# Masked multi-head attention and adjacency layer, each with residual LayerNorm

A Trainium2 kernel in Tile, and a series of changes to it. Each change is traced through the code, then its result is given.

`fast` handles the 64 batch elements as 32 pairs; each steady window overlaps the V, Q and K products of the next pair with the attention of the current pair and the output, adjacency and second-layer products of the pair behind. Matrix products run on PE into four `mm` and four `at` PSUM slots; most use operands cut into high, low and difference parts, whose tiles come from small rings freed by `near` and `far`. DVE cuts operands and adds residuals, Activation evacuates PSUM, takes exponentials and applies the norms, and callbacks queued by `later` are written out by the `tick` at which they fall due. Tile dependencies and slot releases order the engines, and `manual_schedule` fixes the written order on the engines it names. At the end a count of partitions in range decides whether `general` recomputes everything.

## The reference

~~~python
import numpy as np
import jax
import jax.numpy as jnp
def _softmax(x, axis=-1):
    return jax.nn.softmax(x, axis=axis)
def _gelu(x):
    return jax.nn.gelu(x, approximate=True)
def _silu(x):
    return jax.nn.silu(x)
def _sigmoid(x):
    return jax.nn.sigmoid(x)
def _layernorm(x, axis=-1, eps=1e-5):
    m = jnp.mean(x, axis=axis, keepdims=True)
    v = jnp.var(x, axis=axis, keepdims=True)
    return (x - m) / jnp.sqrt(v + eps)
def _scatter_add(tgt, idx, src, axis=0):
    return tgt.at[idx].add(src)
def _segment_sum(src, seg, n):
    return jax.ops.segment_sum(src, seg, n)
kernel_name = 'mk_adj_resnorm_d2_adj_512_afa544'
def setup_inputs(seed: int = 0):
    np.random.seed(seed)
    _w = jnp.asarray
    def _rec_inputs():
        import jax
        import jax.numpy as jnp
        _gk = jax.random.key(seed)
        x = -0.0002928 + 1 * jax.random.normal(jax.random.fold_in(_gk, 1), (64, 256, 512), jnp.float32)
        _a = jax.random.bernoulli(jax.random.fold_in(_gk, 2), 0.125, (256, 256))
        _af = _a.astype(jnp.float32)
        adj = _af
        return x, adj
    x, adj = _rec_inputs()
    def _L0_gnn_setup():
        import jax, jax.numpy as jnp
        import numpy as np
        B, N, D, H = (4, 2048, 512, 8)
        HD = D // H
        key = jax.random.key(seed)
        ks = jax.random.split(key, 10)
        x = jax.random.normal(ks[0], (B, N, D), dtype=jnp.float32)
        adj = (jax.random.uniform(ks[1], (N, N)) < 0.1).astype(jnp.float32)
        s = 1.0 / np.sqrt(D)
        Wq = jax.random.normal(ks[2], (D, D), dtype=jnp.float32) * s
        Wk = jax.random.normal(ks[3], (D, D), dtype=jnp.float32) * s
        Wv = jax.random.normal(ks[4], (D, D), dtype=jnp.float32) * s
        Wo = jax.random.normal(ks[5], (D, D), dtype=jnp.float32) * s
        bq = jnp.zeros((D,), jnp.float32)
        bk = jnp.zeros((D,), jnp.float32)
        bv = jnp.zeros((D,), jnp.float32)
        bo = jnp.zeros((D,), jnp.float32)
        return {'x': x, 'adj': adj, 'Wq': Wq, 'bq': bq, 'Wk': Wk, 'bk': bk, 'Wv': Wv, 'bv': bv, 'Wo': Wo, 'bo': bo}
    _L0_gnn_all = _L0_gnn_setup()
    _L0_gnn_in = {k: v for k, v in _L0_gnn_all.items() if k in ('Wq', 'bq', 'Wk', 'bk', 'Wv', 'bv', 'Wo', 'bo', )}
    del _L0_gnn_all
    def _L1_gnn_setup():
        import jax, jax.numpy as jnp
        import numpy as np
        B, N, D, O = (8, 4096, 512, 512)
        key = jax.random.key(seed)
        k1, k2, k3, k4 = jax.random.split(key, 4)
        x = jax.random.normal(k1, (B, N, D), dtype=jnp.float32)
        adj = jax.random.uniform(k2, (N, N), dtype=jnp.float32)
        weight = jax.random.normal(k3, (D, O), dtype=jnp.float32) * 0.02
        bias = jax.random.normal(k4, (O,), dtype=jnp.float32) * 0.02
        return {'x': x, 'adj': adj, 'weight': weight, 'bias': bias}
    _L1_gnn_all = _L1_gnn_setup()
    _L1_gnn_in = {k: v for k, v in _L1_gnn_all.items() if k in ('weight', 'bias', )}
    del _L1_gnn_all
    return {
        "x": x,
        "adj": adj,
        "L0_gnn_Wq": _L0_gnn_in["Wq"],
        "L0_gnn_bq": _L0_gnn_in["bq"],
        "L0_gnn_Wk": _L0_gnn_in["Wk"],
        "L0_gnn_bk": _L0_gnn_in["bk"],
        "L0_gnn_Wv": _L0_gnn_in["Wv"],
        "L0_gnn_bv": _L0_gnn_in["bv"],
        "L0_gnn_Wo": _L0_gnn_in["Wo"],
        "L0_gnn_bo": _L0_gnn_in["bo"],
        "L1_gnn_weight": _L1_gnn_in["weight"],
        "L1_gnn_bias": _L1_gnn_in["bias"],
    }
def reference(x, adj, L0_gnn_Wq, L0_gnn_bq, L0_gnn_Wk, L0_gnn_bk, L0_gnn_Wv, L0_gnn_bv, L0_gnn_Wo, L0_gnn_bo, L1_gnn_weight, L1_gnn_bias):
    import jax
    import jax.numpy as jnp
    def _L0_gnn_ref(x, adj, Wq, bq, Wk, bk, Wv, bv, Wo, bo):
        import jax, jax.numpy as jnp
        import numpy as np
        B, N, D, H = (4, 2048, 512, 8)
        HD = D // H
        b, n, d = x.shape
        q = (x @ Wq + bq).reshape(b, n, H, HD)
        k = (x @ Wk + bk).reshape(b, n, H, HD)
        v = (x @ Wv + bv).reshape(b, n, H, HD)
        scores = jnp.einsum('bqhd,bkhd->bhqk', q, k) / jnp.sqrt(jnp.float32(HD))
        scores = scores + (1.0 - adj)[None, None, :, :] * -1000000000.0
        attn = jax.nn.softmax(scores, axis=-1)
        out = jnp.einsum('bhqk,bkhd->bqhd', attn, v).reshape(b, n, d)
        return out @ Wo + bo
    def _L1_gnn_ref(x, adj, weight, bias):
        import jax, jax.numpy as jnp
        import numpy as np
        B, N, D, O = (8, 4096, 512, 512)
        y = jnp.einsum('nm,bmd->bnd', adj, x)
        out = jnp.einsum('bnd,do->bno', y, weight) + bias
        return out
    x = _layernorm(x + _L0_gnn_ref(x, adj, L0_gnn_Wq, L0_gnn_bq, L0_gnn_Wk, L0_gnn_bk, L0_gnn_Wv, L0_gnn_bv, L0_gnn_Wo, L0_gnn_bo), axis=-1)
    x = _layernorm(x + _L1_gnn_ref(x, adj, L1_gnn_weight, L1_gnn_bias), axis=-1)
    return x
~~~

## The kernel

This version passes the check below.

~~~python
import math
from contextlib import ExitStack
import concourse.bass as bass
import concourse.tile as tile
from concourse import mybir
from concourse.masks import make_identity
F32 = mybir.dt.float32
F32R = mybir.dt.float32r
I32 = mybir.dt.int32
AF = mybir.ActivationFunctionType
OP = mybir.AluOpType
AX = mybir.AxisListType
P = 128
H = 8
EPS = 1e-5
FINE = 4096.0
MASKED = -1000000000.0
RANGE = 1e15
def tile_adj_resnorm(tc, x, adj, wq, bq, wk, bk, wv, bv, wo, bo, w1, b1, out):
    good = fast(tc, x, adj, wq, bq, wk, bk, wv, bv, wo, bo, w1, b1, out)
    with tc.If(good < P):
        general(tc, x, adj, wq, bq, wk, bk, wv, bv, wo, bo, w1, b1, out)
def fast(tc, x, adj, wq, bq, wk, bk, wv, bv, wo, bo, w1, b1, out):
    nc = tc.nc
    B, N, D = x.shape
    HD = D // H
    DC = D // P
    NC = N // P
    NP = B // 2
    HF = D // 2
    assert B % 2 == 0 and B > 2 and D == 512 and N == 256 and HD == 64
    qscale = 1.0 / math.sqrt(HD)
    xc = x.rearrange("(t b) (c p) d -> t b c p d", b=2, p=P)
    xb = x.rearrange("(t b) (m i) (d q j) -> t d q i (b m) j", b=2, i=32, d=DC, q=4)
    xr = x.rearrange("(t b) (c p) d -> t p b c d", b=2, p=P)
    outr = out.rearrange("(t b) (c p) d -> t b p c d", b=2, p=P)
    ctx = ExitStack()
    pool = lambda name, bufs, **kw: ctx.enter_context(tc.tile_pool(name=name, bufs=bufs, **kw))
    cpool = pool("consts", 1)
    xpool = pool("xp", 1)
    stage = pool("stage", 4)
    parts = pool("parts", 4)
    chunks = pool("chunks", 3)
    differences = pool("differences", 4)
    wring = pool("wr", 6)
    scratch = pool("scratch", 1, space=bass.MemoryType.DRAM)
    rpool = pool("rp", 2)
    one = pool("one", 1)
    qk = pool("qk", 3)
    four = pool("four", 4)
    small = pool("small", 2)
    ps_at = pool("ps_at", 4, space=bass.MemoryType.PSUM)
    ps_mm = pool("ps_mm", 4, space=bass.MemoryType.PSUM)
    XC, R, XF, XG, XL, XD, Q, K, V, E, SM, O, HL, Y, ST, CP, CUT = ({} for _ in range(17))
    def load_x(p, i):
        if p < NP:
            t = XC[p, i] = stage.tile([P, D], F32, name="x")
            for q in range(4):
                nc.sync.dma_start(t[q * 32:(q + 1) * 32].rearrange("i (m j) -> i m j", j=32), xb[p, i, q])
    def load_r(p):
        if p < NP:
            t = rpool.tile([P, 2, NC, D], F32, name="r")
            nc.sync.dma_start(t, xr[p])
            R[p] = [t[:, b] for b in range(2)]
    ones = cpool.tile([P, 32], F32, name="ones")
    nc.gpsimd.memset(ones, 1.0)
    for i in range(4):
        t = XC[0, i] = four.tile([P, D], F32, name="v")
        nc.sync.dma_start(t, xc[0, i // 2, i % 2])
    ident = one.tile([P, P], F32, name="zc")
    make_identity(nc, ident)
    def by_partition(b, name):
        t = cpool.tile([P, DC], F32, name=name)
        nc.sync.dma_start(t, b.rearrange("(c p) -> p c", p=P))
        return t
    def on_all(b, name):
        t = cpool.tile([P, D], F32, name=name)
        nc.sync.dma_start(t, b.partition_broadcast(P))
        return t
    SOURCE = dict(v=wv, q=wq, k=wk, o=wo, l=w1)
    WP, SCRATCH, RAW = {}, {}, {}
    STREAM = [(name, p, i) for w in range(1, NP - 1) for name, p in
              (("o", w - 1), ("v", w + 1), ("q", w + 1), ("k", w + 1),
               *([("l", w - 1)] if w < NP - 2 else [("o", w), ("l", w - 1)])) for i in range(3)]
    def load_w(n=1):
        for _ in range(n):
            if STREAM:
                name, p, i = STREAM.pop(0)
                t = wring.tile([P, DC, D], F32R, name="wr")
                nc.gpsimd.dma_start(t, SCRATCH[name, i])
                WP[name, p, i] = t
    def raw_weight(name, tiles, queue):
        for i in range(3):
            SCRATCH[name, i] = scratch.tile([P, DC, D], F32, name=f"{name}{i}")
        n = DC // len(tiles)
        for i, t in enumerate(tiles):
            for k in range(n):
                RAW[name, i * n + k] = t[:, k]
            w = SOURCE[name][i * n * P:(i + 1) * n * P]
            if name == "o":
                for a in range(n):
                    queue.dma_start(t[:, a], w.rearrange("(h a i) e -> a h i e", h=4, a=2)[a])
            else:
                queue.dma_start(t, w.rearrange("(c p) e -> p c e", p=P))
    def split_w(name, k):
        high, low, diff = (parts.tile([P, D], F32R, name=n) for n in ("high", "low", "diff"))
        cut = one.tile([P, D], F32, name="cut")
        cut_low(RAW[name, k], cut, low)
        difference(RAW[name, k], low, diff)
        nc.scalar.activation(high, cut, AF.Copy)
        nc.scalar.activation(low, low.bitcast(F32), AF.Copy, scale=FINE)
        nc.scalar.activation(diff, diff.bitcast(F32), AF.Copy, scale=-1 / FINE)
        for i, part in enumerate((high, low, diff)):
            nc.sync.dma_start(SCRATCH[name, i][:, k], part.bitcast(F32))
    LOADS = [(1 + n // 4, n % 4) for n in range(4 * NP - 4)]
    def load_next():
        if LOADS:
            load_x(*LOADS.pop(0))
    def cut_low(a, cut, low):
        nc.vector.tensor_scalar(cut.bitcast(I32), a.bitcast(I32), -int(FINE), None, op0=OP.bitwise_and)
        nc.vector.tensor_tensor(low, a, cut, op=OP.subtract)
    def difference(a, low, diff):
        nc.vector.scalar_tensor_tensor(diff, low.bitcast(F32), -(FINE + 1), a, op0=OP.mult, op1=OP.add)
    raw_weight("v", [four.tile([P, 2, D], F32, name="o") for _ in range(2)], nc.scalar)
    nc.scalar.activation(small.tile([P, 1], F32, name="table"), ones[:, 0:1], AF.Exp)
    whole = lambda: [rpool.tile([P, DC, D], F32, name="r")]
    raw_weight("q", whole(), nc.sync)
    bq_s, bk_s = by_partition(bq, "bq"), by_partition(bk, "bk")
    raw_weight("k", whole(), nc.sync)
    adj_s = one.tile([P, NC, N], F32, name="sm")
    nc.sync.dma_start(adj_s, adj.rearrange("(c p) m -> p c m", p=P))
    for _ in range(4):
        load_next()
    bv_s = cpool.tile([P, DC], F32, name="bv")
    for d in range(DC):
        nc.sync.dma_start(bv_s[:, d:d + 1], bv.rearrange("(g h a i u) -> g a h i u", h=4, a=2, i=32, u=1)[d // 2, d % 2])
    bo_s, b1_s = on_all(bo, "bo"), on_all(b1, "b1")
    power = cpool.tile([P, 4], F32, name="power")
    nc.gpsimd.memset(power, -0.5)
    adjT = cpool.tile([P, NC, N], F32R, name="adjT")
    mask = adjT.bitcast(F32)
    acc = cpool.tile([P, N // 32], F32, name="acc")
    def adj_t():
        pt = ps_mm.tile([P, NC, N], F32, name="mm")
        for mc in range(NC):
            for c in range(NC):
                nc.tensor.transpose(pt[:, mc, c * P:(c + 1) * P], adj_s[:, c, mc * P:(mc + 1) * P], ident)
        nc.vector.tensor_copy(adjT, pt)
        square = one.tile([P, NC, N], F32, name="vc")
        nc.vector.tensor_tensor(square, adj_s, adj_s, op=OP.mult)
        nc.vector.tensor_tensor(square, square, adj_s, op=OP.not_equal)
        nc.vector.memset(acc, 0.0)
        nc.vector.tensor_reduce(acc[:, 0:1], square, AX.XY, OP.max)
        nc.vector.tensor_scalar(acc, acc, RANGE * RANGE, None, op0=OP.mult)
    def bv_wo():
        wide = one.tile([P, DC, P], F32, name="vc")
        nc.vector.tensor_copy(wide, bv_s[:, :, None].to_broadcast([P, DC, P]))
        pm = ps_mm.tile([P, D], F32, name="mm")
        for d in range(DC):
            nc.tensor.matmul(pm, wide[:, d, :], RAW["o", d], start=d == 0, stop=d == DC - 1)
        nc.vector.tensor_tensor(bo_s, bo_s, pm, op=OP.add)
    due = []
    def later(n, f, *args):
        due.append([n, f, args])
    def tick():
        for d in due:
            d[0] -= 1
        ready = [d for d in due if d[0] <= 0]
        due[:] = [d for d in due if d[0] > 0]
        for _, f, args in ready:
            f(*args)
    BANKS = {}
    def x_t(p, i):
        xs = XC.pop((p, i))
        if p == 0:
            pt = ps_mm.tile([P, DC, P], F32, name="mm")
            if i == 0:
                for d in range(DC):
                    if d % 2 == 0:
                        t = qk.tile([P, 2, D], F32, name="kT")
                    XF[p, d] = t[:, d % 2]
            for d in range(DC):
                nc.tensor.transpose(pt[:, d, :], xs[:, d * P:(d + 1) * P], ident)
            for d in range(DC):
                to = XF[p, d][:, i * P:(i + 1) * P]
                if d % 2:
                    nc.scalar.activation(to, pt[:, d], AF.Copy)
                else:
                    nc.vector.tensor_copy(to, pt[:, d])
        else:
            if p > 1:
                XF[p, i] = xpool.tile([P, D], F32, name="xT")
                XC[p, i] = xs
            elif i % 2 == 0:
                t = four.tile([P, 2, D], F32, name="o")
                XF[p, i], XF[p, i + 1] = t[:, 0], t[:, 1]
            nc.vector.transpose(XF[p, i], xs)
            if p == 1:
                load_next()
    def x_parts(p, k):
        XG[p, k], XL[p, k] = (parts.tile([P, D], F32R, name=n) for n in ("high", "low"))
        cut_low(XF[p, k], XC[p, k], XL[p, k])
        later(1, x_high, p, k)
    def x_diff(p, k):
        XD[p, k] = parts.tile([P, D], F32R, name="diff")
        difference(XF.pop((p, k)), XL[p, k], XD[p, k])
    def x_high(p, k):
        nc.scalar.activation(XG[p, k], XC.pop((p, k)), AF.Copy)
        load_next()
    def chunk_parts(name, p, j):
        a = (O if name == "o" else Y)[p, j // 2][:, j % 2].rearrange("p k i -> p (k i)")
        cut = one.tile([P, D], F32, name="cut")
        high, low = (chunks.tile([P, D], F32R, name=n) for n in ("chigh", "clow"))
        diff = differences.tile([P, D], F32R, name="cdiff")
        cut_low(a, cut, low)
        difference(a, low, diff)
        CP[name, p, j] = high, low, diff
        CUT[name, p, j] = cut
        later(1, chunk_high, name, p, j)
    def chunk_high(*chunk):
        if chunk in CUT:
            nc.scalar.activation(CP[chunk][0], CUT.pop(chunk), AF.Copy)
    def operands(name, p, j, i, k):
        if (name, p, i) in WP:
            w = WP[name, p, i][:, k]
            rows = CP[name, p, j][i][:, k * P:(k + 1) * P] if name in "ol" else (XG, XL, XD)[i][p, k]
        else:
            w, rows = RAW[name, k], XF[p, k]
        if name in "vqk":
            return (rows[:, j * P:(j + 1) * P], w) if name == "v" else (w[:, j * P:(j + 1) * P], rows)
        return rows, w
    def part_product(pm, name, p, j, i):
        begins = (name, p, 1) in WP
        for k in range(DC):
            nc.tensor.matmul(pm, *operands(name, p, j, i, k), start=k == 0 and i == begins, stop=k == DC - 1,
                             skip_group_check=True)
    def near(name, p, j):
        chunk_high(name, p, j)
        pm = BANKS[name, p, j] = ps_mm.tile([P, D], F32, name="mm")
        if (name, p, 1) in WP:
            part_product(pm, name, p, j, 1)
        part_product(pm, name, p, j, 0)
        if (name, p, 1) in WP:
            nc.scalar.activation(pm, pm, AF.Copy, scale=1 + 1 / FINE)
    def far(name, p, j):
        pm = BANKS.pop((name, p, j))
        if (name, p, 2) in WP:
            part_product(pm, name, p, j, 2)
        b, c = divmod(j, 2)
        if name in "ol":
            r = R[p][b][:, c]
            if p < NP - 2:
                if j == 0:
                    ST[p, name] = small.tile([P, 4], F32, name="sums")
                nc.vector.scalar_tensor_tensor(r, pm, 1.0, r, op0=OP.mult, op1=OP.add, accum_out=ST[p, name][:, j:j + 1])
                if j == 3:
                    norm(p, name)
            else:
                nc.vector.tensor_tensor(r, r, pm, op=OP.add)
                norm_tile(p, name, j)
        elif name == "v":
            if c == 0:
                V[p, b] = four.tile([P, NC, D], F32, name="v")
            nc.scalar.activation(V[p, b][:, c], pm, AF.Copy)
        else:
            T, bias = (K, bk_s) if name == "k" else (Q, bq_s)
            if c == 0:
                T[p, b] = qk.tile([P, 2, 2, N], F32, name=name + "T")
            nc.scalar.activation(T[p, b][:, c].rearrange("p b i -> p (b i)"), pm, AF.Identity, bias=bias[:, j:j + 1])
    UNITS = [(g, b) for g in range(2) for b in range(2)]
    def scores(p, u):
        g, b = UNITS[u]
        for kc in range(NC):
            sc = [ps_at.tile([P, 2, N], F32, name="at") for s in range(2)]
            for a in range(2):
                for s in range(2):
                    r = slice(s * HD, (s + 1) * HD)
                    nc.tensor.matmul(sc[s][:, a, :], K[p, g][r, a, b, kc * P:(kc + 1) * P], Q[p, g][r, a, b, :],
                                     start=True, stop=True)
            e = E[p, u, kc] = one.tile([P, 2, 2, N], F32, name=f"e{kc}")
            for s in range(2):
                nc.scalar.activation(e[:, s], sc[s], AF.Exp, scale=qscale)
            later(1 + kc, masked, p, u, kc)
    def masked(p, u, kc):
        e = E[p, u, kc].rearrange("p s a n -> p (s a) n")
        nc.vector.tensor_tensor(e, e, mask[:, kc:kc + 1, :].to_broadcast([P, 4, N]), op=OP.mult)
        if kc:
            later(1, summed, p, u)
    def summed(p, u):
        sm = SM[p, u] = one.tile([P, 2, 2, N], F32, name="sm")
        nc.vector.tensor_tensor(sm, E[p, u, 0], E[p, u, 1], op=OP.add)
    def values(p, u):
        g, b = UNITS[u]
        if g == 0:
            O[p, b] = four.tile([P, NC, DC, P], F32, name="o")
        while (p, u) not in SM:
            tick()
        e = [E.pop((p, u, kc)) for kc in range(NC)]
        sm = SM.pop((p, u))
        at = ps_at.tile([P, 2, N], F32, name="at")
        for h in range(4):
            nc.tensor.matmul(at[h * 32:(h + 1) * 32, 0, :], ones, sm[:, h % 2, h // 2, :], start=True, stop=True)
        zc = one.tile([P, N], F32, name="zc")
        nc.scalar.activation(zc, at[:, 0, :], AF.Copy)
        at = ps_at.tile([P, 2, N], F32, name="at")
        for a in range(2):
            for kc in range(NC):
                for h in range(4):
                    col = g * HF + h * HD + a * 32
                    nc.tensor.matmul(at[h * 32:(h + 1) * 32, a, :], V[p, b][:, kc, col:col + 32],
                                     e[kc][:, h % 2, h // 2, :], start=kc == 0, stop=kc == NC - 1)
        vc = one.tile([P, 2, N], F32, name="vc")
        nc.scalar.activation(vc, at, AF.Copy)
        divided(p, u, vc, zc)
    def divided(p, u, vc, zc):
        g, b = UNITS[u]
        z = one.tile([P, N], F32, name="z")
        nc.vector.transpose(z, zc)
        z1 = z.rearrange("p (j k) -> p j k", k=32)[:, :, 0]
        rz = small.tile([P, N // 32], F32, name="rz")
        nc.vector.reciprocal(rz, z1)
        rs = one.tile([P, N], F32, name="zc")
        nc.vector.transpose(rs, rz[:, :, None].to_broadcast([P, N // 32, 32]))
        nc.vector.tensor_tensor(O[p, b][:, :, 2 * g:2 * g + 2].rearrange("p c a i -> p a c i"),
                                vc.rearrange("p a (c i) -> p a c i", c=NC),
                                rs.rearrange("p (c i) -> p c i", c=NC)[:, None].to_broadcast([P, 2, NC, P]), op=OP.mult)
        seen = small.tile([P, N // 32], F32, name="seen")
        nc.gpsimd.tensor_tensor(seen, rz, z1, op=OP.add)
        nc.gpsimd.tensor_tensor(acc, acc, seen, op=OP.add)
    def biased(p, b, bias):
        nc.vector.tensor_tensor(R[p][b], R[p][b], bias[:, None, :].to_broadcast([P, NC, D]), op=OP.add)
    def with_bo(p, b):
        biased(p, b, bo_s)
    def norm(p, name):
        mean = small.tile([P, 4], F32, name="mean")
        nc.vector.tensor_scalar(mean, ST.pop((p, name)), -1 / D, None, op0=OP.mult)
        squares = small.tile([P, 4], F32, name="squares")
        for j in range(4):
            later(1 + j // 2, squared, p, j, mean, squares)
        later(2, inverse_roots, p, name, mean, squares)
    def squared(p, j, mean, squares):
        waste = one.tile([P, D], mybir.dt.bfloat16, name="z")
        nc.scalar.activation(waste, R[p][j // 2][:, j % 2], AF.Square, bias=mean[:, j:j + 1], accum_out=squares[:, j:j + 1])
    def inverse_roots(p, name, mean, squares):
        nc.vector.tensor_scalar(squares, squares, 1 / D, EPS, op0=OP.mult, op1=OP.add)
        rstd = small.tile([P, 4], F32, name="rstd")
        nc.gpsimd.tensor_tensor(rstd, squares, power, op=OP.pow)
        later(1, less_of, p, name, 0, mean, rstd)
    def norm_tile(p, name, j):
        st = small.tile([P, nc.vector.BN_STATS_DIM], F32, name="st")
        nc.vector.bn_stats(st, R[p][j // 2][:, j % 2])
        mv = small.tile([P, nc.vector.BN_AGGR_DIM], F32, name="mv")
        nc.vector.bn_aggr(mv, st)
        ve = small.tile([P, 1], F32, name="ve")
        nc.vector.tensor_scalar(ve, mv[:, 1:2], EPS, None, op0=OP.add)
        rstd = small.tile([P, 1], F32, name="rstd1")
        nc.gpsimd.tensor_tensor(rstd, ve, power[:, 0:1], op=OP.pow)
        mean = small.tile([P, 1], F32, name="mean1")
        nc.vector.tensor_scalar(mean, mv[:, 0:1], -1.0, None, op0=OP.mult)
        later(1, less_of, p, name, j, mean, rstd)
    def less_of(p, name, j, mean, rstd):
        n = rstd.shape[1]
        less = small.tile([P, n], F32, name=f"less{n}")
        nc.vector.tensor_tensor(less, mean, rstd, op=OP.mult)
        for i in range(n):
            later(1 + i // 2, normed, p, name == "l", j + i, rstd[:, i:i + 1], less[:, i:i + 1])
    def normed(p, layer, j, rstd, less):
        b, c = divmod(j, 2)
        r = R[p][b][:, c]
        nc.scalar.activation(r, r, AF.Identity, scale=rstd, bias=less)
        if layer and p >= NP - 2:
            nc.sync.dma_start(outr[p, b, :, c], r)
        elif layer and c:
            nc.sync.dma_start(outr[p, b], R[p][b])
        if layer and j == 3:
            R.pop(p)
            if p + 2 < NP - 1:
                load_r(p + 2)
        if layer == 0 and c and (b == 0 or p >= NP - 2):
            for half in range(2):
                later(1 + half, halves, p, b, half)
    def halves(p, b, half):
        if p < NP - 2 or b == 0:
            hl = one.tile([P, 2, NC, HF], F32R, name=f"hl{half}")
        else:
            hl = qk.tile([P, 2, NC, HF], F32R, name=("qT", "kT")[half])
        HL[p, b, half] = hl
        r = R[p][b][:, :, half * HF:(half + 1) * HF]
        nc.scalar.activation(hl[:, 0], r, AF.Copy)
        nc.vector.tensor_tensor(hl[:, 1], r, hl[:, 0].bitcast(F32), op=OP.subtract)
    def adj_x(p, i):
        b, half = divmod(i, 2)
        if half == 0:
            Y[p, b] = four.tile([P, NC, DC, P], F32, name="o")
        while (p, b, half) not in HL:
            tick()
        hl = HL.pop((p, b, half))
        pm = ps_mm.tile([P, 2, N], F32, name="mm")
        for j in range(2):
            for mc in range(NC):
                for i in range(2):
                    nc.tensor.matmul(pm[:, j, :], hl[:, i, mc, j * P:(j + 1) * P], adjT[:, mc, :],
                                     start=mc == 0 and i == 0, stop=mc == NC - 1 and i == 1)
        nc.scalar.activation(Y[p, b][:, :, 2 * half:2 * half + 2].rearrange("p c j i -> p j c i"), pm.rearrange("p j (c i) -> p j c i", c=NC), AF.Copy)
        if half:
            later(1, biased, p, b, b1_s)
        if p < NP - 2 and b == 0:
            later(1, halves, p, 1, half)
    LAGGED = []
    def caught_up(n=0):
        while len(LAGGED) > n:
            name, p, j = LAGGED.pop(0)
            far(name, p, j)
            if j == 3 and (name, p, 2) in WP:
                load_w()
    def block(name, p, j):
        near(name, p, j)
        if j == 3 and (name, p, 0) in WP:
            load_w(2)
        LAGGED.append((name, p, j))
        caught_up(2 if (name, p, 0) in WP else 0)
    def between(w):
        ahead, behind = w + 1, w - 1
        b = lambda name: [(block, name, behind if name in "ol" else ahead, j) for j in range(4)]
        v, q, k, o, l = (b(n) for n in "vqkol")
        c = lambda name, p: [(chunk_parts, name, p, j) for j in range(4)]
        y = [(adj_x, behind, i) for i in range(4)]
        bo_steps = [(with_bo, w, b) for b in range(2)]
        x_steps = [(x_t, w + 2, i) for i in range(4) if w + 2 < NP]
        x1 = [[s for f in (x_t, x_parts) for s in [(f, w + 2, i)] if w + 2 < NP] for i in range(4)]
        x2 = [[(x_diff, w + 2, i)] if w + 2 < NP else [] for i in range(4)]
        slot, f1 = [None], [(caught_up, 1)]
        f0 = [(caught_up,)]
        split = lambda name: [(split_w, name, i) for i in range(4)]
        mixed = lambda m, n: [s for pair in zip(m, n) for s in pair]
        halves_tiles = lambda: [one.tile([P, 2, D], F32, name=f"hl{i}") for i in range(2)]
        if w == -1:
            return [(x_t, 0, i) for i in range(4)] + mixed(v, split("v")) + mixed(q, split("q")) + [(adj_t,)] + \
                mixed(k, x_steps)
        if w == 0:
            raw_weight("o", halves_tiles(), nc.sync)
            PENDING[:] = [s for m, n in zip(x1, x2) for s in m + n]
            return slot + mixed(v, split("k")) + slot + q[:3] + split("o") + [(bv_wo,), (load_w, 3)] + \
                [(lambda: raw_weight("l", halves_tiles(), nc.sync),)] + slot + q[3:] + k[:2] + split("l") + \
                [(load_r, 0)] + slot + k[2:] + bo_steps + c("o", w)[:2] + \
                [(load_w, 3), (load_r, 1)]
        co, cl = c("o", behind), c("l", behind)
        seq = slot + co[2:3] + o[:1] + f1 + co[3:] + o[1:2] + PENDING[:6] + o[2:] + PENDING[6:] + f1 + slot + f0 + v + q[:1] + slot + q[1:2] + f1 + \
            y[:1] + f0 + y[1:2] + q[2:3] + (cl[:2] if w < NP - 2 else []) + y[2:3] + f0 + y[3:] + q[3:] + \
            (cl[2:3] if w < NP - 2 else []) + k[:1] + bo_steps + slot + k[1:2]
        PENDING[:] = x1[3] + x2[3]
        if w == NP - 2:
            co = c("o", w)
            return seq + k[2:3] + co[:1] + k[3:] + co[1:2] + [(block, "o", w, 0)] + cl[:1] + [(block, "o", w, 1)] + cl[1:2]
        seq += k[2:] + x1[0] + l[:1] + f1 + x2[0] + x1[1] + x2[1] + l[1:2] + cl[3:] + \
            l[2:3] + c("o", w)[:1] + x1[2] + x2[2] + l[3:] + f1 + c("o", w)[1:2]
        return seq
    PENDING = []
    def slot(before, unit):
        if before[0] >= 0:
            values(*before)
        scores(*unit)
    def steps(seq, units):
        for step in seq:
            if step is None:
                before = units.pop(0)
                step = slot, before, units[0]
            f, *args = step
            f(*args)
            if f in (block, slot, adj_x, values, split_w):
                tick()
    def window(w):
        steps(between(w), [(w - 1, 3)] + [(w, u) for u in range(4)])
    def last_window():
        p, q = NP - 2, NP - 1
        for name, r in (("o", p), ("l", p - 1)):
            for i in range(3):
                for to in range(r + 1, NP):
                    WP[name, to, i] = WP[name, r, i]
        def rows_of_q():
            R[q] = [four.tile([P, NC, D], F32, name="v") for b in range(2)]
            for b in range(2):
                nc.sync.dma_start(R[q][b], xr[q][:, b])
        pairs = {"r": p - 1, "p": p, "q": q}
        def some(what):
            for word in what.split():
                if word == "slot":
                    yield None
                elif word == "f":
                    yield (caught_up,)
                elif word[0] == "y":
                    yield from ((caught_up,), *((adj_x, pairs[word[1]], 2 * int(word[2]) + i) for i in range(2)))
                else:
                    yield chunk_parts if word[0] == "c" else block, word[-3], pairs[word[-2]], int(word[-1])
        bo_steps = [(with_bo, q, b) for b in range(2)]
        seq = [None, (rows_of_q,), *some("lr0 cop2 lr1 cop3 op2 clr2 op3 clr3 f slot yp0 lr2 yp1"), *bo_steps,
               *some("slot coq0 lr3 coq1 oq0 clp0 oq1 clp1 f slot lp0 clp2 lp1 clp3 yq0"), (values, q, 3),
               *some("lp2 coq2 lp3 coq3 oq2 clq0 oq3 f clq1 lq0 lq1 yq1 clq2 clq3 lq2 lq3 f")]
        steps(seq, [(p, 3), (q, 0), (q, 2), (q, 1), (q, 3)])
        while due:
            tick()
    with tc.manual_schedule(engines={mybir.EngineType.PE, mybir.EngineType.DVE}):
        window(-1)
    with tc.manual_schedule(engines={mybir.EngineType.PE}):
        window(0)
    with tc.manual_schedule(engines={mybir.EngineType.PE, mybir.EngineType.Activation, mybir.EngineType.DVE}):
        for w in range(1, NP - 1):
            window(w)
    with tc.manual_schedule(engines={mybir.EngineType.PE}):
        last_window()
    good = one.tile([P, N // 32], F32, name="good")
    nc.vector.tensor_scalar(good, acc, RANGE, None, op0=OP.is_le)
    least = one.tile([P, 1], F32, name="least")
    nc.vector.tensor_reduce(least, good, AX.X, OP.min)
    count = ps_mm.tile([P, 1], F32, name="mm")
    nc.tensor.matmul(count[0:32], ones, least, start=True, stop=True)
    n_good = one.tile([1, 1], mybir.dt.int32, name="n_good")
    nc.vector.tensor_copy(n_good, count[0:1])
    got = nc.values_load(n_good[0:1, 0:1], min_val=0, max_val=P,
                         skip_runtime_bounds_check_because="it counts partitions")
    ctx.close()
    return got
def general(tc, x, adj, wq, bq, wk, bk, wv, bv, wo, bo, w1, b1, out):
    nc = tc.nc
    B, N, D = x.shape
    DC, NC, G, HG = D // P, N // P, 2, H // 2
    xr = x.rearrange("b (c p) d -> b p c d", p=P)
    outr = out.rearrange("b (c p) d -> b p c d", p=P)
    with ExitStack() as ctx:
        cpool = ctx.enter_context(tc.tile_pool(name="g_consts", bufs=1))
        work = ctx.enter_context(tc.tile_pool(name="g_work", bufs=1))
        small = ctx.enter_context(tc.tile_pool(name="g_small", bufs=2))
        ps_sc = ctx.enter_context(tc.tile_pool(name="g_sc", bufs=1, space=bass.MemoryType.PSUM))
        ps_mm = ctx.enter_context(tc.tile_pool(name="g_mm", bufs=2, space=bass.MemoryType.PSUM))
        ident = cpool.tile([P, P], F32, name="g_ident")
        make_identity(nc, ident)
        def weights(w, name):
            t = cpool.tile([P, DC, D], F32, name=name)
            nc.sync.dma_start(t, w.rearrange("(c p) e -> p c e", p=P))
            return t
        def on_all(b, name):
            t = cpool.tile([P, D], F32, name=name)
            nc.sync.dma_start(t, b.partition_broadcast(P))
            return t
        def by_partition(b, name):
            t = cpool.tile([P, DC], F32, name=name)
            nc.sync.dma_start(t, b.rearrange("(c p) -> p c", p=P))
            return t
        wq_s, wk_s, wv_s = weights(wq, "g_wq"), weights(wk, "g_wk"), weights(wv, "g_wv")
        wo_s, w1_s = weights(wo, "g_wo"), weights(w1, "g_w1")
        bq_s, bk_s = by_partition(bq, "g_bq"), by_partition(bk, "g_bk")
        bv_s, bo_s, b1_s = on_all(bv, "g_bv"), on_all(bo, "g_bo"), on_all(b1, "g_b1")
        adj_s = cpool.tile([P, NC, N], F32, name="g_adj")
        nc.sync.dma_start(adj_s, adj.rearrange("(c p) m -> p c m", p=P))
        mask = cpool.tile([P, NC, N], F32, name="g_mask")
        nc.vector.tensor_scalar(mask, adj_s, -1.0, 1.0, op0=OP.mult, op1=OP.add)
        nc.vector.tensor_scalar(mask, mask, MASKED, None, op0=OP.mult)
        adjT = cpool.tile([P, NC, N], F32, name="g_adjT")
        pt = ps_mm.tile([P, NC, N], F32, name="g_mm")
        for mc in range(NC):
            for c in range(NC):
                nc.tensor.transpose(pt[:, mc, c * P:(c + 1) * P], adj_s[:, c, mc * P:(mc + 1) * P], ident)
        nc.vector.tensor_copy(adjT, pt)
        power = cpool.tile([P, 1], F32, name="g_power")
        nc.gpsimd.memset(power, -0.5)
        def flipped(to, rows, c):
            pt = ps_mm.tile([P, DC, P], F32, name="g_mm")
            for d in range(DC):
                nc.tensor.transpose(pt[:, d, :], rows[:, c, d * P:(d + 1) * P], ident)
            nc.vector.tensor_copy(to[:, :, c * P:(c + 1) * P], pt)
        def product(left, right, n):
            pm = ps_mm.tile([P, n], F32, name="g_mm")
            for d in range(DC):
                nc.tensor.matmul(pm, left(d), right(d), start=d == 0, stop=d == DC - 1)
            return pm
        def layer_norm(y, res, pm):
            nc.vector.tensor_tensor(y, pm, res, op=OP.add)
            st = small.tile([P, nc.vector.BN_STATS_DIM], F32, name="g_st")
            nc.vector.bn_stats(st, y)
            mv = small.tile([P, nc.vector.BN_AGGR_DIM], F32, name="g_mv")
            nc.vector.bn_aggr(mv, st)
            ve = small.tile([P, 1], F32, name="g_ve")
            nc.vector.tensor_scalar(ve, mv[:, 1:2], EPS, None, op0=OP.add)
            rstd = small.tile([P, 1], F32, name="g_rstd")
            nc.gpsimd.tensor_tensor(rstd, ve, power, op=OP.pow)
            nc.vector.tensor_scalar(y, y, mv[:, 0:1], rstd, op0=OP.subtract, op1=OP.mult)
        with tc.For_i(0, B, 1) as i:
            X = work.tile([P, NC, D], F32, name="g_x")
            nc.sync.dma_start(X, xr[bass.ds(i, 1)].rearrange("o p c d -> p (o c) d"))
            XT = work.tile([P, DC, N], F32, name="g_xT")
            for c in range(NC):
                flipped(XT, X, c)
            QT = work.tile([P, DC, N], F32, name="g_qT")
            KT = work.tile([P, DC, N], F32, name="g_kT")
            for w, b, to in ((wq_s, bq_s, QT), (wk_s, bk_s, KT)):
                for c in range(DC):
                    pm = product(lambda d: w[:, d, c * P:(c + 1) * P], lambda d: XT[:, d, :], N)
                    nc.vector.tensor_scalar(to[:, c, :], pm, b[:, c:c + 1], None, op0=OP.add)
            nc.vector.tensor_scalar(QT, QT, 1.0 / math.sqrt(D // H), None, op0=OP.mult)
            V = work.tile([P, NC, D], F32, name="g_v")
            for c in range(NC):
                pm = product(lambda d: XT[:, d, c * P:(c + 1) * P], lambda d: wv_s[:, d, :], D)
                nc.vector.tensor_tensor(V[:, c, :], pm, bv_s, op=OP.add)
                nc.vector.tensor_tensor(X[:, c, :], X[:, c, :], bo_s, op=OP.add)
            O = work.tile([P, NC, D], F32, name="g_o")
            for c in range(NC):
                for g in range(G):
                    sc = ps_sc.tile([P, 2, HG // 2, N], F32, name="g_sc")
                    for a in range(HG // 2):
                        for s in range(2):
                            r = slice(s * 64, (s + 1) * 64)
                            nc.tensor.matmul(sc[:, s, a, :], QT[r, g * 2 + a, c * P:(c + 1) * P],
                                             KT[r, g * 2 + a, :], start=True, stop=True)
                    e = work.tile([P, HG, N], F32, name="g_e")
                    nc.vector.tensor_tensor(e, sc.rearrange("p s a n -> p (s a) n"),
                                            mask[:, c:c + 1, :].to_broadcast([P, HG, N]), op=OP.add)
                    top = small.tile([P, HG], F32, name="g_top")
                    nc.vector.tensor_reduce(top, e, AX.X, OP.max, negate=True)
                    total = small.tile([P, HG], F32, name="g_total")
                    for j in range(HG):
                        nc.scalar.activation(e[:, j, :], e[:, j, :], AF.Exp, bias=top[:, j:j + 1],
                                             accum_out=total[:, j:j + 1])
                    rs = small.tile([P, HG], F32, name="g_rs")
                    nc.vector.reciprocal(rs, total)
                    eT = work.tile([P, NC, HG, P], F32, name="g_eT")
                    for kc in range(NC):
                        pt = ps_mm.tile([P, HG, P], F32, name="g_mm")
                        for j in range(HG):
                            nc.tensor.transpose(pt[:, j, :], e[:, j, kc * P:(kc + 1) * P], ident)
                        nc.vector.tensor_copy(eT[:, kc], pt)
                    pv = ps_mm.tile([P, HG, 64], F32, name="g_mm")
                    for j in range(HG):
                        h = g * HG + 2 * (j % 2) + j // 2
                        for kc in range(NC):
                            nc.tensor.matmul(pv[:, j, :], eT[:, kc, j, :], V[:, kc, h * 64:(h + 1) * 64],
                                             start=kc == 0, stop=kc == NC - 1)
                    for j in range(HG):
                        h = g * HG + 2 * (j % 2) + j // 2
                        nc.vector.tensor_scalar(O[:, c, h * 64:(h + 1) * 64], pv[:, j, :], rs[:, j:j + 1], None,
                                                op0=OP.mult)
            for c in range(NC):
                flipped(XT, O, c)
            for c in range(NC):
                pm = product(lambda d: XT[:, d, c * P:(c + 1) * P], lambda d: wo_s[:, d, :], D)
                layer_norm(X[:, c, :], X[:, c, :], pm)
            for d in range(DC):
                pm = ps_mm.tile([P, N], F32, name="g_mm")
                for mc in range(NC):
                    nc.tensor.matmul(pm, X[:, mc, d * P:(d + 1) * P], adjT[:, mc, :], start=mc == 0,
                                     stop=mc == NC - 1)
                nc.vector.tensor_copy(QT[:, d, :], pm)
            for c in range(NC):
                nc.vector.tensor_tensor(X[:, c, :], X[:, c, :], b1_s, op=OP.add)
                pm = product(lambda d: QT[:, d, c * P:(c + 1) * P], lambda d: w1_s[:, d, :], D)
                layer_norm(V[:, c, :], X[:, c, :], pm)
            nc.sync.dma_start(outr[bass.ds(i, 1)].rearrange("o p c d -> p (o c) d"), V)
_INS = ['x', 'adj', 'L0_gnn_Wq', 'L0_gnn_bq', 'L0_gnn_Wk', 'L0_gnn_bk', 'L0_gnn_Wv', 'L0_gnn_bv',
        'L0_gnn_Wo', 'L0_gnn_bo', 'L1_gnn_weight', 'L1_gnn_bias']
_OUTS = [((64, 256, 512), 'float32')]
def kernel(**inputs):
    import numpy as _np
    import concourse.bacc as _bacc
    import concourse.tile as _tile
    from concourse import mybir as _mybir
    from concourse.bass_utils import run_bass_kernel_spmd as _run
    nc = _bacc.Bacc("TRN2", target_bir_lowering=False, num_devices=1)
    arrays, args = {}, []
    for name in _INS:
        a = _np.ascontiguousarray(inputs[name])
        arrays[f"in_{name}_dram"] = a
        args.append(nc.dram_tensor(f"in_{name}_dram", a.shape, _mybir.dt.from_np(a.dtype), kind="ExternalInput").ap())
    for i, (shape, dtype) in enumerate(_OUTS):
        dt = _mybir.dt.from_np(_np.dtype(dtype))
        args.append(nc.dram_tensor(f"out_{i}_dram", shape, dt, kind="ExternalOutput").ap())
    with _tile.TileContext(nc) as tc:
        tile_adj_resnorm(tc, *args)
    r = _run(nc, [arrays], core_ids=[0])
    got = tuple(r.results[0][f"out_{i}_dram"] for i in range(len(_OUTS)))
    return got[0]
~~~

## The check

Each version is built for the chip and then run in the instruction-level simulator with its race detector on. The run must end, and the outputs must be finite and agree with the reference within bounds. A version can fail by a data race (a PSUM bank conflict among them), a semaphore race, a deadlock, NaN or inf, wrong values, a read of memory that it has not written, or a refusal by the build. The simulator fills memory that was never written with NaN and refuses most reads of bytes that still belong to an earlier tile. Tile gives a tile its slot at its first write; tiles of one tag take their slots in the order in which the code first writes them, while other ready work may be reordered; a deadlock over slots is found when the kernel is built.

## Change 1, to the kernel above

~~~diff
--- before.py
+++ after.py
@@ -506,7 +506,7 @@
     with tc.manual_schedule(engines={mybir.EngineType.PE, mybir.EngineType.Activation, mybir.EngineType.DVE}):
         for w in range(1, NP - 1):
             window(w)
-    with tc.manual_schedule(engines={mybir.EngineType.PE}):
+    with tc.manual_schedule(engines={mybir.EngineType.PE, mybir.EngineType.Activation}):
         last_window()
     good = one.tile([P, N // 32], F32, name="good")
     nc.vector.tensor_scalar(good, acc, RANGE, None, op0=OP.is_le)
~~~

Activation joins PE in the manual schedule around `last_window`, so its instructions there are issued in the order written while DVE stays free. Two things are to be checked: whether every Activation instruction of `last_window` waits only on work that needs no later Activation instruction, and whether each `chunk_high` is written early enough to free the single `cut` slot for the next `chunk_parts`.

`near` ends with a scale that waits on its own block's matmuls, whose chunk got its `chunk_high` in an earlier tick or at the head of `near`. `normed` reads `less` from an earlier tick. Further waits pass through DVE. `waste` shares tag `"z"` with `divided`: the last two `squared` of `norm(p - 1, "l")` fall in the tick of the slot after `clp1`, so they follow that slot's transpose into `z`, which needs `zc`, copied by Activation earlier in the slot, and the `z` slot that the first two `squared` leave. `adj_x` copies into `Y`, one of four `"o"` slots, freed by `chunk_parts` reads written before it. DVE is unordered, so its other ready work does not queue behind a stalled chunk.

In `seq` a ticking step separates the chunks, as in `cop2 lr1 cop3 op2`, and that tick writes `chunk_high` before the next `cut`. Only `clq2 clq3` are adjacent, and `near` for `lq2` starts with `chunk_high(name, p, j)`, ahead of its matmuls. Each `chunk_high` finds a `chigh` slot: at most one earlier chunk is unread then, against three slots.

Verdict: it passes the check.

Result: the version passed the check.

## Change 2, to the kernel above

~~~diff
--- before.py
+++ after.py
@@ -170,6 +170,8 @@
         for _, f, args in ready:
             f(*args)
     BANKS = {}
+    DEEP = [("l", NP - 3, 1), ("l", NP - 3, 3)] + [(n, p, j) for n in "ol" for p in (NP - 2, NP - 1) for j in (1, 3)]
+    DEEP.remove(("o", NP - 2, 1))
     def x_t(p, i):
         xs = XC.pop((p, i))
         if p == 0:
@@ -210,8 +212,11 @@
     def chunk_parts(name, p, j):
         a = (O if name == "o" else Y)[p, j // 2][:, j % 2].rearrange("p k i -> p (k i)")
         cut = one.tile([P, D], F32, name="cut")
-        high, low = (chunks.tile([P, D], F32R, name=n) for n in ("chigh", "clow"))
-        diff = differences.tile([P, D], F32R, name="cdiff")
+        if (name, p, j) in DEEP:
+            high, low, diff = (parts.tile([P, D], F32R, name=n) for n in ("high", "low", "diff"))
+        else:
+            high, low = (chunks.tile([P, D], F32R, name=n) for n in ("chigh", "clow"))
+            diff = differences.tile([P, D], F32R, name="cdiff")
         cut_low(a, cut, low)
         difference(a, low, diff)
         CP[name, p, j] = high, low, diff
@@ -493,9 +498,9 @@
                 else:
                     yield chunk_parts if word[0] == "c" else block, word[-3], pairs[word[-2]], int(word[-1])
         bo_steps = [(with_bo, q, b) for b in range(2)]
-        seq = [None, (rows_of_q,), *some("lr0 cop2 lr1 cop3 op2 clr2 op3 clr3 f slot yp0 lr2 yp1"), *bo_steps,
-               *some("slot coq0 lr3 coq1 oq0 clp0 oq1 clp1 f slot lp0 clp2 lp1 clp3 yq0"), (values, q, 3),
-               *some("lp2 coq2 lp3 coq3 oq2 clq0 oq3 f clq1 lq0 lq1 yq1 clq2 clq3 lq2 lq3 f")]
+        seq = [None, (rows_of_q,), *some("cop2 cop3 lr0 clr2 lr1 clr3 op2 op3 f slot yp0 lr2 yp1"), *bo_steps,
+               *some("slot coq0 coq1 lr3 clp0 clp1 oq0 oq1 f clp2 clp3 slot lp0 lp1 yq0"), (values, q, 3),
+               *some("coq2 coq3 lp2 lp3 clq0 clq1 oq2 oq3 f lq0 lq1 yq1 clq2 clq3 lq2 lq3 f")]
         steps(seq, [(p, 3), (q, 0), (q, 2), (q, 1), (q, 3)])
         while due:
             tick()
~~~

Chunks listed in `DEEP` take their three tiles from `parts` instead of `chunks` and `differences`, and `last_window` prepares most chunks in adjacent pairs ahead of the blocks. Two things are to be checked: whether the four slots each of `high`, `low` and `diff` are released by earlier readers before each `DEEP` chunk needs one, and whether `chunk_high` frees the single `cut` between paired `chunk_parts`.

Nine `DEEP` chunks are written in the order `cl[1:2]`, `cop3`, `clr3`, `coq1`, `clp1`, `clp3`, `coq3`, `clq1`, `clq3`. Before them the `x` parts of pair `NP - 1` hold all four slots until `k[3]` has run `near` and `far`. `cl[1:2]` follows `(block, "o", w, 1)`, whose `caught_up(2)` issues that `far`; the first four chunks take these slots. `clp1` needs `lr1` and the `far` in `op3`'s block; `clp3` needs `op3` and `f`; `coq3` needs `lr3` and the `far` in `oq1`'s block; `clq1` needs `oq1` and `f`; `clq3` needs `lp1` and `yq0`'s `caught_up`. Every releaser is written earlier.

`cop3` needs the one `cut` that `chunk_high` of `cop2` reads, and no tick lies between them. `last_window` fixes only PE, so Activation issues that copy once `cut` and a `chigh` slot are ready. The slot's third-last user has had its block: `("o", NP - 2, 0)` before `cop2`, `lr0` before `coq0`, `op2` before `clp0`, `lr2` before `clp2`, `oq0` before `coq2`, `lp0` before `clq0`, `lp2` before `clq2`.

Verdict: it passes the check.

Result: the version passed the check.

## Change 3, on top of change 2

~~~diff
--- before.py
+++ after.py
@@ -212,11 +212,8 @@
     def chunk_parts(name, p, j):
         a = (O if name == "o" else Y)[p, j // 2][:, j % 2].rearrange("p k i -> p (k i)")
         cut = one.tile([P, D], F32, name="cut")
-        if (name, p, j) in DEEP:
-            high, low, diff = (parts.tile([P, D], F32R, name=n) for n in ("high", "low", "diff"))
-        else:
-            high, low = (chunks.tile([P, D], F32R, name=n) for n in ("chigh", "clow"))
-            diff = differences.tile([P, D], F32R, name="cdiff")
+        high, low = (chunks.tile([P, D], F32R, name=n) for n in ("chigh", "clow"))
+        diff = differences.tile([P, D], F32R, name="cdiff")
         cut_low(a, cut, low)
         difference(a, low, diff)
         CP[name, p, j] = high, low, diff
~~~

Every chunk again takes its tiles from `chunks` and `differences`, while the paired order in `last_window` stays. Two things are to be checked: whether each `chigh`, `clow` and `cdiff` slot that a chunk waits for is released by a block that PE can reach without that chunk, and whether the single `cut` passes from chunk to chunk without waiting on a later one.

`near` frees `chigh` and `clow`, three slots each; `far`, delayed two blocks by `LAGGED`, frees `cdiff`, four slots. When `cop2` is written, `cl[:2]` hold two `clow`, and `("o", p, 0)`, `("o", p, 1)` and `cl[:2]` hold four `cdiff`. The `clow` of `cop3`, `clr2` and `clr3` come from `lr0`, `lr1` and `op2`. The `cdiff` of `cop2`, `cop3`, `clr2` and `clr3` come from the `far` in the blocks `lr0`, `lr1`, `op2` and `op3`, whose `near` reads no `cdiff`. Later, `clp1` gets `clow` from `oq0` and `cdiff` in `oq1`; `clp3` gets `clow` from `lp0`, `coq3` from `lp2`, `clq1` from `oq2`; `clq0` and `clq1` get `cdiff` in `oq2` and `oq3`. Each of these blocks reads only chunks written before the waiting one.

`cut` has two readers: the subtraction, which needs `clow`, and `chunk_high`, which needs `chigh`. Both slots come from the same `near` just named. Activation and DVE are unordered in `last_window`, so each issues its reader as the slot opens, and `cut` passes on.

Verdict: it passes the check.

Result: the version passed the check.

## Change 4, on top of change 2

~~~diff
--- before.py
+++ after.py
@@ -103,7 +103,11 @@
             else:
                 queue.dma_start(t, w.rearrange("(c p) e -> p c e", p=P))
     def split_w(name, k):
-        high, low, diff = (parts.tile([P, D], F32R, name=n) for n in ("high", "low", "diff"))
+        if name == "l":
+            high, low = (chunks.tile([P, D], F32R, name=n) for n in ("chigh", "clow"))
+            diff = differences.tile([P, D], F32R, name="cdiff")
+        else:
+            high, low, diff = (parts.tile([P, D], F32R, name=n) for n in ("high", "low", "diff"))
         cut = one.tile([P, D], F32, name="cut")
         cut_low(RAW[name, k], cut, low)
         difference(RAW[name, k], low, diff)
@@ -170,7 +174,7 @@
         for _, f, args in ready:
             f(*args)
     BANKS = {}
-    DEEP = [("l", NP - 3, 1), ("l", NP - 3, 3)] + [(n, p, j) for n in "ol" for p in (NP - 2, NP - 1) for j in (1, 3)]
+    DEEP = [("o", NP - 2, 1)]
     DEEP.remove(("o", NP - 2, 1))
     def x_t(p, i):
         xs = XC.pop((p, i))
@@ -444,13 +448,12 @@
                 mixed(k, x_steps)
         if w == 0:
             raw_weight("o", halves_tiles(), nc.sync)
-            PENDING[:] = [s for m, n in zip(x1, x2) for s in m + n]
+            x_all = [s for m, n in zip(x1, x2) for s in m + n]
             return slot + mixed(v, split("k")) + slot + q[:3] + split("o") + [(bv_wo,), (load_w, 3)] + \
-                [(lambda: raw_weight("l", halves_tiles(), nc.sync),)] + slot + q[3:] + k[:2] + split("l") + \
-                [(load_r, 0)] + slot + k[2:] + bo_steps + c("o", w)[:2] + \
-                [(load_w, 3), (load_r, 1)]
+                [(lambda: raw_weight("l", halves_tiles(), nc.sync),)] + slot + q[3:] + k[:2] + x_all[:6] + \
+                [(load_r, 0)] + slot + k[2:] + x_all[6:] + bo_steps + c("o", w)[:2] + [(load_w, 3), (load_r, 1)]
         co, cl = c("o", behind), c("l", behind)
-        seq = slot + co[2:3] + o[:1] + f1 + co[3:] + o[1:2] + PENDING[:6] + o[2:] + PENDING[6:] + f1 + slot + f0 + v + q[:1] + slot + q[1:2] + f1 + \
+        seq = slot + co[2:3] + o[:1] + f1 + co[3:] + o[1:2] + PENDING[:6] + o[2:] + PENDING[6:] + f1 + slot + f0 + (mixed(v, split("l")) if w == 1 else v) + q[:1] + slot + q[1:2] + f1 + \
             y[:1] + f0 + y[1:2] + q[2:3] + (cl[:2] if w < NP - 2 else []) + y[2:3] + f0 + y[3:] + q[3:] + \
             (cl[2:3] if w < NP - 2 else []) + k[:1] + bo_steps + slot + k[1:2]
         PENDING[:] = x1[3] + x2[3]
~~~

The split of weight `l` moves into the first steady window between the `v` blocks, using chunk tiles; the `x` parts move into window 0, and `DEEP` becomes empty. Two things are to be checked: whether `split_w` finishes reading the raw `l` tiles in `hl0` and `hl1` before `halves` is written to reuse them, and whether `chigh`, `clow` and `cdiff` suffice for both users.

`raw_weight("l", halves_tiles(), nc.sync)` puts `RAW["l", 0]` and `RAW["l", 1]` in `hl0` and the other two in `hl1`, one slot each. In window 1 `f0` runs `far("o", 0, 3)`, which calls `norm`; then `mixed(v, split("l"))` makes eight steps, each followed by `tick`. Ticks 1 and 2 write `squared` and `inverse_roots`, tick 3 `less_of`, tick 4 the first two `normed`, which queue `halves`. Tick 5 fills `hl0`, already read by splits 0 and 1. Tick 6, after split 2, fills `hl1`, but split 3 still has to read `RAW["l", 3]` and is written two steps later.

Here Activation and DVE both keep written order. Activation's copy into `hl[:, 0]` waits for the one `hl1` slot, held until DVE runs split 3. DVE stands before that at the subtraction into `hl[:, 1]`, which reads `hl[:, 0]`. Neither can move.

Chunk slots do not decide this: by `f0` every `o` chunk has run `near` and `far`, leaving three `chigh`, three `clow` and four `cdiff`.

Verdict: it deadlocks.

Result: the version deadlocked.

~~~text
DeadlockException: Deadlock detected!
Tile x_1617 (needed by I-1618, InstDMACopy from kernel.py::59) is waiting for a slot of tag 'x' (without tag= or offset=, a tile's tag is its name) of pool 'stage' (bufs=4); all of that tag's slots are held by x_847, x_853, x_973, x_979.
Tile r_1986 (needed by I-1987, InstDMACopy from kernel.py::63) is waiting for a slot of tag 'r' (without tag= or offset=, a tile's tag is its name) of pool 'rp' (bufs=2); all of that tag's slots are held by r_790, r_913.
Tile wr_1352 (needed by I-1353, InstDMACopy from kernel.py::90) is waiting for a slot of tag 'wr' (without tag= or offset=, a tile's tag is its name) of pool 'wr' (bufs=6); all of that tag's slots are held by wr_1052, wr_1054, wr_1130, wr_1243, wr_1245, wr_911.
[cut]
~~~

## Change 5, on top of change 2

~~~diff
--- before.py
+++ after.py
@@ -103,7 +103,11 @@
             else:
                 queue.dma_start(t, w.rearrange("(c p) e -> p c e", p=P))
     def split_w(name, k):
-        high, low, diff = (parts.tile([P, D], F32R, name=n) for n in ("high", "low", "diff"))
+        if name == "l":
+            high, low = (chunks.tile([P, D], F32R, name=n) for n in ("chigh", "clow"))
+            diff = differences.tile([P, D], F32R, name="cdiff")
+        else:
+            high, low, diff = (parts.tile([P, D], F32R, name=n) for n in ("high", "low", "diff"))
         cut = one.tile([P, D], F32, name="cut")
         cut_low(RAW[name, k], cut, low)
         difference(RAW[name, k], low, diff)
@@ -472,7 +476,7 @@
                 step = slot, before, units[0]
             f, *args = step
             f(*args)
-            if f in (block, slot, adj_x, values, split_w):
+            if f in (block, slot, adj_x, values):
                 tick()
     def window(w):
         steps(between(w), [(w - 1, 3)] + [(w, u) for u in range(4)])
@@ -511,7 +515,7 @@
     with tc.manual_schedule(engines={mybir.EngineType.PE, mybir.EngineType.Activation, mybir.EngineType.DVE}):
         for w in range(1, NP - 1):
             window(w)
-    with tc.manual_schedule(engines={mybir.EngineType.PE}):
+    with tc.manual_schedule(engines={mybir.EngineType.PE, mybir.EngineType.Activation, mybir.EngineType.DVE}):
         last_window()
     good = one.tile([P, N // 32], F32, name="good")
     nc.vector.tensor_scalar(good, acc, RANGE, None, op0=OP.is_le)
~~~

The `l` split takes chunk tiles, `split_w` steps no longer call `tick`, and `last_window` fixes the order of Activation and DVE as well as PE. Two things are to be checked: whether paired `chunk_parts` on DVE wait for `cut` only on a `chunk_high` that Activation reaches without later DVE work, and whether callbacks queued by `later` still run before their results are needed.

`clp2 clp3` stand side by side, so DVE, in fixed order, cuts `clp2` and then needs the single `cut` again for `clp3`. It is held until Activation's `chunk_high` of `clp2`, written in the tick of the following `slot`. Before that, `oq1` had three lagged blocks, so `caught_up(2)` ran `far("l", p - 1, 3)`, and `norm` queued four `squared` at 1, 1, 2 and 2. Two fell in `oq1`'s tick; the other two fall in the slot's tick, ahead of `chunk_high`, which was queued later.

`waste` in `squared` has tag `"z"`, one slot, and the slot's `divided` writes a `z` of that tag earlier in the code. The circle is: `clp3` on DVE waits for `chunk_high` of `clp2`; Activation has `squared` before it; `squared` follows `divided`'s `z` in tag order; that transpose is on DVE behind `clp3`.

The callbacks hold: in windows -1 and 0 only `masked`, `summed` and `chunk_high` are queued, and `values` ticks until `SM` is there while `near` calls `chunk_high` itself.

Verdict: it deadlocks.

Result: the version deadlocked.

~~~text
DeadlockException: Deadlock detected!
Tile cut_25162 (needed by I-25166, InstTensorScalarPtr from kernel.py::124) is waiting for a slot of tag 'cut' (without tag= or offset=, a tile's tag is its name) of pool 'one' (bufs=1); all of that tag's slots are held by cut_25155.
If the tiles on a line above must be live at the same time, raise bufs= for their tag or give some of them another tag.
  line 684, in kernel: with _tile.TileContext(nc) as tc:
~~~

## Change 6, to the kernel above

~~~diff
--- before.py
+++ after.py
@@ -439,11 +439,10 @@
                 mixed(k, x_steps)
         if w == 0:
             raw_weight("o", halves_tiles(), nc.sync)
-            PENDING[:] = [s for m, n in zip(x1, x2) for s in m + n]
+            x_all = [s for m, n in zip(x1, x2) for s in m + n]
             return slot + mixed(v, split("k")) + slot + q[:3] + split("o") + [(bv_wo,), (load_w, 3)] + \
-                [(lambda: raw_weight("l", halves_tiles(), nc.sync),)] + slot + q[3:] + k[:2] + split("l") + \
-                [(load_r, 0)] + slot + k[2:] + bo_steps + c("o", w)[:2] + \
-                [(load_w, 3), (load_r, 1)]
+                [(lambda: raw_weight("l", halves_tiles(), nc.sync),)] + slot + q[3:] + k[:2] + x_all[:6] + \
+                [(load_r, 0)] + slot + k[2:] + x_all[6:] + split("l") + bo_steps + c("o", w)[:2] + [(load_w, 3), (load_r, 1)]
         co, cl = c("o", behind), c("l", behind)
         seq = slot + co[2:3] + o[:1] + f1 + co[3:] + o[1:2] + PENDING[:6] + o[2:] + PENDING[6:] + f1 + slot + f0 + v + q[:1] + slot + q[1:2] + f1 + \
             y[:1] + f0 + y[1:2] + q[2:3] + (cl[:2] if w < NP - 2 else []) + y[2:3] + f0 + y[3:] + q[3:] + \
~~~

The third pair's `x_t`, `x_parts` and `x_diff` steps move from window 1 into window 0, and the split of `l` follows them. Two things are to be checked: whether the `parts` slots that `split_w` needs for `l` are released by PE work not itself waiting on that split, and whether the single `cut` reaches the `o` chunks before their blocks need it.

`x_all` writes `x_parts(2, k)` for `k` 0 to 3 ahead of `split("l")`, taking all four `low` slots of `parts`. Window 0's blocks are of pair 1 and use `RAW` and `XF`, since `STREAM` begins `v` at pair 2. The last readers of `XG[2, k]` and `XL[2, k]` are therefore the `v`, `q` and `k` blocks of window 1, and the slots open after `near` of its `k[3]`. `split_w("l", 0)` is the fifth user: it writes `cut`, then its subtraction into `low` waits.

`cut` has one slot. Split 0's is read by that waiting subtraction and by the copy into `high`, so it stays held. Next in tag order are splits 1, 2 and 3, then `c("o", w)[:2]`.

PE keeps written order, and in window 1 `o[:1]` comes before `v`, `q` and `k`. `near("o", 0, 0)` needs that chunk's `clow` and `chigh`, made from its `cut`. So PE waits for the chunk, the chunk for `cut`, `cut` for split 0, and split 0 for `k` blocks behind PE's stalled one.

Verdict: it deadlocks.

Result: the version deadlocked.

~~~text
DeadlockException: Deadlock detected!
Tile cut_919 (needed by I-920, InstTensorScalarPtr from kernel.py::120) is waiting for a slot of tag 'cut' (without tag= or offset=, a tile's tag is its name) of pool 'one' (bufs=1); all of that tag's slots are held by cut_894.
Tile low_892 (needed by I-896, InstTensorTensor from kernel.py::121) is waiting for a slot of tag 'low' (without tag= or offset=, a tile's tag is its name) of pool 'parts' (bufs=4); all of that tag's slots are held by low_777, low_785, low_878, low_886.
Tile wr_1104 (needed by I-1105, InstDMACopy from kernel.py::90) is waiting for a slot of tag 'wr' (without tag= or offset=, a tile's tag is its name) of pool 'wr' (bufs=6); all of that tag's slots are held by wr_683, wr_685, wr_687, wr_971, wr_973, wr_975.
[cut]
~~~
